# A change to a kernel

A Trainium2 kernel in raw Bass. Each change is traced through the code before it is run; then its result is given, and at the end why.

## The inputs

From the reference program:

~~~python
kernel_name = 'mk_cond_seq_d4_seqx_r4_7ec04a'
~~~

The reference program's inputs, by name, type and shape:

~~~text
x: float32 [4, 512, 256]
condB_gatescore: float32 [4]
itok_B_0_15: int32 [4]
itok_B_0_7: int32 [4]
itok_B_34_63: int32 [4]
fside_Bx16xSxS_0: float32 [4, 16, 512, 512]
mask_Bx1xSxS_bk0: bool [4, 1, 512, 512]
L0_cond_Wq: float32 [256, 256]
L0_cond_bq: float32 [256]
L0_cond_Wk: float32 [256, 256]
L0_cond_bk: float32 [256]
L0_cond_Wv: float32 [256, 256]
L0_cond_bv: float32 [256]
L0_cond_Wo: float32 [256, 256]
L0_cond_bo: float32 [256]
L0_cond_W1: float32 [256, 1024]
L0_cond_b1: float32 [1024]
L0_cond_W2: float32 [1024, 256]
L0_cond_b2: float32 [256]
L0_cond_gamma1: float32 [256]
L0_cond_beta1: float32 [256]
L0_cond_gamma2: float32 [256]
L0_cond_beta2: float32 [256]
L1_cond_down_W: float32 [64, 256]
L1_cond_down_b: float32 [64]
L1_cond_up_W: float32 [256, 64]
L1_cond_up_b: float32 [256]
L1_cond_expert_W: float32 [16, 64, 64]
L1_cond_expert_b: float32 [16, 64]
L1_cond_domain_emb: float32 [16, 64]
L1_cond_ln_gamma: float32 [256]
L1_cond_ln_beta: float32 [256]
L2_cond_Wi: float32 [8, 256, 1024]
L2_cond_bi: float32 [8, 1024]
L2_cond_Wo: float32 [8, 1024, 256]
L2_cond_bo: float32 [8, 256]
L2_cond_gamma: float32 [8, 256]
L2_cond_beta: float32 [8, 256]
L3_cond_W_ada: float32 [256, 512]
L3_cond_b_ada: float32 [512]
L3_cond_Wq: float32 [256, 256]
L3_cond_bq: float32 [256]
L3_cond_Wk: float32 [256, 256]
L3_cond_bk: float32 [256]
L3_cond_Wv: float32 [256, 256]
L3_cond_bv: float32 [256]
L3_cond_Wo: float32 [256, 256]
L3_cond_bo: float32 [256]
L3_cond_W1: float32 [256, 1024]
L3_cond_b1: float32 [1024]
L3_cond_W2: float32 [1024, 256]
L3_cond_b2: float32 [256]
L3_cond_g2: float32 [256]
L3_cond_beta2: float32 [256]
~~~

## The kernel

This version passes the check below. Parts that the changes do not touch are left out, as marked.

~~~python
from contextlib import ExitStack
import concourse.bass as bass
from concourse import mybir
P = 128
B, S, D, F = 4, 512, 256, 1024
H, DH = 16, 16
NT = S // P
ND = D // P
NF = F // P
A = 64
E16, E8 = 16, 8
GH = 4
HH = H // 2
UNITS = H * NT
QUADS = UNITS // GH
BATCH = 4 * GH
BATCHES = UNITS // BATCH
PT_RING = 8
ROW_RING = 32
BIAS_RING = 6
NEG = -1e30
PARTS_Q = 5
PARTS_K = 3
STACK = [(0, 2, 0, 0), (2, 3, 1, 0), (5, 3, 2, 0)]
ALU = mybir.AluOpType
ACT = mybir.ActivationFunctionType
AX_X = mybir.AxisListType.X
F32 = mybir.dt.float32
BF16 = mybir.dt.bfloat16
I32 = mybir.dt.int32
U8 = mybir.dt.uint8
TWO_PI = 6.283185307179586
PI_HI = 6.28125
PI_MID = round((TWO_PI - PI_HI) * 2 ** 23) / 2 ** 23
PI_LO = TWO_PI - PI_HI - PI_MID
PI_LIMIT = 3.1415925
ROUND = 12582912.0
RSQRT_MAGIC = 1597463007.0
ATTENTIONS = [(0, 0), (1, 0), (2, 0), (0, 1), (3, 0), (1, 1), (2, 1), (3, 1)]
ATT = {sl: a for a, sl in enumerate(ATTENTIONS)}
ALL_UNITS = UNITS * len(ATTENTIONS)
BIASED = {a: n for n, a in enumerate(a for a, (_, l) in enumerate(ATTENTIONS) if l == 1)}
TURN_LAG = 2
ACT_LAG = 3
BIAS_AT = 3
VEC_LAG = 3
SUM_AT = 17
VALUES_AT = 8
SPREAD_AT = 21
SPREAD_COPY_AT = 22
NORM_AT = 23
EVENTS = []
SLOTS = 4
RSQRT_STEPS = 4 + 3 * 3
def at(tick, engine, step, *args):
    EVENTS.append((tick, engine, step, args))
def plan_norm(t, s, k):
    for i in range(2):
        at(t + i, "v", "stats", s, k, i)
    for i in range(RSQRT_STEPS):
        at(t + 2 + i // SLOTS, f"v{i % SLOTS}", "rsqrt", s, k, i)
    for i in range(2):
        if k in (3, 4, 5):
            at(t + 3 + i, "v", "apply", s, k, i)
            at(t + 5 + i, "v", "apply_late", s, k, i)
        else:
            at(t + 5, "v", "apply", s, k, i)
    if k == 1:
        at(t + 6, "p", "res_l0", s)
    if k == 6:
        at(t + 6, "p", "res_l3", s)
def plan_turn(t, s, k):
    at(t, "pe", "turn_tokens", s, k)
    at(t + 1, "v", "feature_half", s, k)
    at(t + 1, "a", "feature_half", s, k)
# ... lines 76 to 78 left out
            u = t + 6 * c
            at(u + i % 2, "pe", "qk", s, l, i)
            at(u + 1, "a", "hi", s, l, i)
            at(u + 2, "v", "rest", s, l, i)
            at(u + 3, "a", "mid", s, l, i)
            at(u + 4, "v", "lo", s, l, i)
            at(u + 4, "sp", "parts", s, l, i)
    at(t + 2, "pe", "v", s, l, 0)
    at(t + 3, "v", "v", s, l, 0)
    at(t + 4, "pe", "v", s, l, 1)
    at(t + 5, "v", "v", s, l, 1)
def plan_ffn(t, s, f):
    for j, (dt, da) in enumerate(zip((0, 0, 1, 3, 4, 5, 7, 8), (1, 1, 1, 5, 5, 5, 8, 8))):
        at(t + dt, "pe", "hidden", s, f, j)
        at(t + da, "a", "gelu", s, f, j)
    for i in range(NT):
        at(t + 9 + i, "pe", "ff_out", s, f, i)
    at(t + 11, "v", "ff_add", s, f, 0)
    at(t + 13, "v", "ff_add", s, f, 1)
def plan_out(t, s, l):
    for i in range(2):
        at(t + i, "pe", "project", s, l, i)
        at(t + i + 1, "v", "residual", s, l, i)
def qkv0(t, s):
    plan_turn(t, s, 0)
    plan_qkv(t + 3, s, 0)
def block0(t, s):
    plan_turn(t, s, 1)
    plan_ffn(t + 3, s, 0)
    t += 17
    at(t, "pe", "turn_expert", s)
    plan_turn(t, s, 2)
    at(t + 1, "v", "expert", s)
    at(t + 3, "pe", "down", s)
    at(t + 3, "a", "down", s)
    at(t + 5, "pe", "expert", s)
    at(t + 5, "a", "expert", s)
    at(t + 6, "pe", "up", s)
    at(t + 6, "v", "up_add", s, 0)
    at(t + 7, "v", "up_add", s, 1)
def block2(t, s):
    plan_turn(t, s, 3)
    at(t + 1, "p", "res_l2", s)
    plan_ffn(t + 3, s, 1)
def qkv3(t, s):
    plan_turn(t, s, 4)
    plan_qkv(t + 3, s, 1)
def block3(t, s):
    plan_turn(t, s, 5)
    plan_ffn(t + 3, s, 2)
    at(t + 17, "a", "store", s)
def norm(k):
    return lambda t, s: plan_norm(t, s, k)
STACKS_AT = [(-6, 5)] + [(-28, 4)] * 2 + [(-7, 4)] + [(-28, 4)] * 3 + [(-7, 4)]
BESIDE = [
    [(0, norm(0), 1), (6, qkv0, 1), (24, norm(0), 2)],
    [(11, qkv0, 2), (12, norm(1), 0), (23, block0, 0), (48, norm(3), 0), (55, block2, 0), (72, norm(4), 0)],
    [(21, block0, 1), (15, norm(1), 1), (22, norm(5), 0), (46, qkv3, 0), (47, norm(3), 1), (58, block2, 1),
     (54, norm(0), 3), (76, norm(4), 1)],
    [(15, qkv0, 3), (19, norm(1), 2), (27, block0, 2), (28, norm(5), 1), (52, norm(3), 2)],
    [(11, qkv3, 1), (12, norm(6), 0), (23, block2, 2), (40, block3, 0), (41, norm(4), 2), (48, norm(5), 2)],
    [(11, qkv3, 2), (12, norm(1), 3), (23, block0, 3), (48, norm(3), 3)],
    [(11, block2, 3), (12, norm(6), 1), (28, block3, 1), (29, norm(4), 3), (36, norm(5), 3), (45, qkv3, 3)],
    [(9, norm(6), 2), (15, block3, 2)],
    [(9, norm(6), 3), (15, block3, 3)],
]
OUTPUT_AT = [None, 8, 8, 12, 8, 8, 8, 8, 8]
for _a, (_s, _l) in enumerate(ATTENTIONS):
    for _c, _t in enumerate(STACKS_AT[_a]):
        at(UNITS * _a + _t, "a" if _a + _c == 0 else "sp", "stack", _s, _l, _c)
plan_norm(-20, 0, 0)
at(-14, "v", "setup_scale")
qkv0(-14, 0)
at(10, "v", "setup_angles")
at(10, "a", "setup_sin")
at(20, "v", "setup_silu")
at(21, "pe", "setup")
at(22, "v", "setup_weights")
for _a, _stages in enumerate(BESIDE):
    if _a:
        plan_out(UNITS * _a + OUTPUT_AT[_a], *ATTENTIONS[_a - 1])
    for _t, _plan, _s in _stages:
        _plan(UNITS * _a + _t, _s)
def last_tick(engine, step, *args):
    return max(t for t, e, st, a in EVENTS if e == engine and st == step and a[:len(args)] == args)
def first_tick(engine, step, *args):
    return min(t for t, e, st, a in EVENTS if e == engine and st == step and a[:len(args)] == args)
def plan_loads():
    ffns = sorted((first_tick("pe", "hidden", s, f), s, f) for s in range(B) for f in range(3))
    for n, (_, s, f) in enumerate(ffns):
        if n:
            _, s0, f0 = ffns[n - 1]
            at(last_tick("pe", "hidden", s0, f0) + 1, "sp", "w1", s, f)
            at(last_tick("pe", "ff_out", s0, f0) + 1, "sp", "w2", s, f)
        else:
            at(0, "sp", "w1", s, f)
            at(0, "sp", "w2", s, f)
    at(1, "sp", "expert", 0)
    at(24, "sp", "rows", 0)
    at(25, "sp", "bias_first")
    for s in range(1, B):
        at(last_tick("a", "expert", s - 1) + 1, "sp", "expert", s)
        at(last_tick("a", "feature_half", s - 1, 4) + 1, "sp", "rows", s)
plan_loads()
LAST = max(e[0] for e in EVENTS)
FIRST = min(e[0] for e in EVENTS)
def dense_steps(engine):
    steps = {}
    for t, e, step, args in EVENTS:
        if e == engine:
            steps.setdefault(t, []).append((step, args))
    return steps
def order(engine, step, key):
    found = sorted(((t, n, key(args)) for n, (t, e, st, args) in enumerate(EVENTS) if e == engine and st == step),
                   key=lambda x: x[:2])
    out = {}
    for _, _, k in found:
        out.setdefault(k, len(out))
    return out
TURN = order("pe", "turn_tokens", lambda a: a)
NTH = {(s, k): sum(1 for x in TURN if x[1] == k and TURN[x] < n) for (s, k), n in TURN.items()}
FFN = order("pe", "hidden", lambda a: a[:2])
QKV = order("pe", "qk", lambda a: a[:2])
OUTP = order("pe", "project", lambda a: a[:2])
QKV_BEFORE = {sf: sum(1 for t, e, st, a in EVENTS if e == "pe" and st == "qk" and a[2] == 0 and t < t0)
              for t0, sf in sorted((t, a[:2]) for t, e, st, a in EVENTS if e == "pe" and st == "hidden" and a[2] == 0)}
ADAPT = order("pe", "down", lambda a: a[0])
assert QKV == ATT and OUTP == ATT and all(ADAPT[s] == s for s in range(B))
_gelus = {t for t, e, st, a in EVENTS if st == "gelu"}
ON_ACT = [U % 2 == 1 and not {U + ACT_LAG - 1, U + ACT_LAG - 2} & _gelus for U in range(ALL_UNITS)]
COPIES_A = [sum(ON_ACT[:U]) for U in range(ALL_UNITS + 1)]
LOADS_A = 12
LOADS_B = 9 + 2 * 4 + 6 + 3 + 4 + 1
EXPERT_LOADS = 3
ROW_LOADS = 5
BIAS_PAIRS = UNITS // 2 * len(BIASED)
def build(nc, T, out):
    with ExitStack() as ctx:
        def sb(name, shape, dt=F32):
            return ctx.enter_context(nc.sbuf_tensor(name, shape, dt))
        def sem(name):
            return ctx.enter_context(nc.semaphore(name))
# ... lines 221 to 246 left out
        xy = [sb(f"xy{i}", [P, NT, D]) for i in range(B)]
# ... lines 248 to 283 left out
        q_dram = nc.dram_tensor("q_parts", (H, PARTS_Q, DH, S), BF16).ap()
        k_dram = nc.dram_tensor("k_parts", (H, PARTS_K, DH, S), BF16).ap()
        ada_dram = nc.dram_tensor("ada_rows", (B, 2 * D), F32).ap()
        bank = [ctx.enter_context(nc.psum_tensor(f"bank{i}", [P, S], F32)) for i in range(8)]
# ... lines 288 to 332 left out
        g_done = sem("g_done")
        f2_psum = sem("f2_psum")
        ff_done = sem("ff_done")
# ... lines 336 to 341 left out
        stored = sem("stored")
        ctx.enter_context(nc.allow_non_contiguous_dma(reason="vectors of a few hundred elements, features on the partitions"))
        block = ctx.enter_context(nc.Block())
        def unit(U):
            a, u = divmod(U, UNITS)
            l = ATTENTIONS[a][1]
            c, t, e, j = u // (2 * NT * GH), u // (2 * GH) % NT, u // GH % 2, u % GH
            return a, l, c, t, e, j, HH * c + 2 * j + e, (t + 1) * P if l == 0 else S
        def bias_pair(U):
            return (BIASED[U // UNITS] * UNITS + U % UNITS) // 2
        def prob_of(U):
            _, l, _, _, _, _, _, n = unit(U)
            return prob[:, U % 3, 0:n] if l == 0 else bias[:, bias_pair(U) % BIAS_RING, U % 2, :]
        def res_count(s, layer):
            name, n = {0: ("res_l0", 2), 2: ("res_l2", 1), 3: ("res_l3", 1)}[layer]
            total = 0
            for _, _, step, args in sorted((t, i, st, a) for i, (t, e, st, a) in enumerate(EVENTS)
                                           if e == "p" and st.startswith("res")):
                total += NT * (2 if step == "res_l0" else 1)
                if step == name and args[0] == s:
                    return total
        def load_bias(eng, n):
            a = [x for x in BIASED if BIASED[x] == n // (UNITS // 2)][0]
            _, _, _, t, _, _, hd, _ = unit(UNITS * a + n % (UNITS // 2) * 2)
            src = T["fside_Bx16xSxS_0"][ATTENTIONS[a][0], hd:hd + 3:2, t * P:(t + 1) * P, :]
            eng.dma_start(bias[:, n % BIAS_RING, :, :], src.rearrange("h p k -> p h k")).then_inc(bias_in[n % BIAS_RING], 16)
        def stack(eng, s, l, c):
            a, hs = ATT[s, l], slice(c * HH, (c + 1) * HH)
            eng.wait_ge(parts_out[2 * c], 16 * PARTS_Q * (a + 1))
            eng.wait_ge(parts_out[2 * c + 1], 16 * PARTS_K * (a + 1))
            if a:
                eng.wait_ge(s_psum, UNITS * (a - 1) + UNITS // 2 * (c + 1))
            for r, k, q0, k0 in STACK:
                rows = slice(r * DH, (r + k) * DH)
                eng.dma_start(qs[rows, hs, :],
                              q_dram[hs, q0:q0 + k].rearrange("h p d t -> (p d) h t")).then_inc(stack_in[c], 16)
                eng.dma_start(ks[rows, hs, :],
                              k_dram[hs, k0:k0 + k].rearrange("h p d t -> (p d) h t")).then_inc(stack_in[c], 16)
        @block.sync
        def _(sp):
            sp.dma_start(xy[0][:], T["x"][0].rearrange("(t p) d -> p t d", p=P)).then_inc(x_in[0], 16)
            sp.dma_start(norm_w[0][:, 0:2], T["L0_cond_gamma1"].rearrange("(c p) -> p c", p=P)).then_inc(load_a, 16)
            sp.dma_start(norm_w[0][:, 2:4], T["L0_cond_beta1"].rearrange("(c p) -> p c", p=P)).then_inc(load_a, 16)
# ... lines 385 to 393 left out
            for s in range(1, B):
                sp.dma_start(xy[s][:], T["x"][s].rearrange("(t p) d -> p t d", p=P)).then_inc(x_in[s], 16)
            def ffn_source(s, f, part):
                if f == 1:
                    e8 = sp.value_load(idx[0:1, B + s:B + s + 1], min_val=0, max_val=E8 - 1)
                    return T["L2_cond_Wi" if part == 1 else "L2_cond_Wo"][bass.ds(e8, 1)].rearrange("a d f -> (a d) f")
                return T[f"L{0 if f == 0 else 3}_cond_W{part}"]
            def load_w1(s, f):
                n = FFN[s, f]
                if n:
                    sp.wait_ge(f1_psum, NF * n)
                sp.dma_start(w1[:], ffn_source(s, f, 1).rearrange("(c p) n -> p c n", p=P)).then_inc(w1_in, 16)
            def load_w2(s, f):
                n = FFN[s, f]
                if n:
                    sp.wait_ge(f2_psum, 2 * n)
                sp.dma_start(w2[:], ffn_source(s, f, 2).rearrange("(c p) n -> p c n", p=P)).then_inc(w2_in, 16)
            def parts_to_dram(s, l, i):
                a, c, is_k = ATT[s, l], i // 2, i % 2
                hs = slice(c * HH, (c + 1) * HH)
                if a:
                    sp.wait_ge(stack_in[c], 96 * a)
                sp.wait_ge(lo_done, 4 * a + i + 1)
                dram, n = (k_dram, PARTS_K) if is_k else (q_dram, PARTS_Q)
                for j in range(n):
                    sp.dma_start(dram[hs, j].rearrange("h d t -> h (d t)"),
                                 parts[i % 2][:, j % 3, :]).then_inc(parts_out[i], 16)
            def bias_first():
                sp.wait_ge(setup_v, SETUP_V)
                for n in range(BIAS_RING):
                    load_bias(sp, n)
            def expert(s):
                if s:
                    sp.wait_ge(ad_act, 2 * s)
                e16 = sp.value_load(idx[0:1, s:s + 1], min_val=0, max_val=E16 - 1)
                sp.dma_start(exp_w[:], T["L1_cond_expert_W"][bass.ds(e16, 1)].rearrange("a o i -> (a o) i")).then_inc(expert_in, 16)
                sp.dma_start(exp_b[:, 0:1], T["L1_cond_expert_b"][bass.ds(e16, 1)].rearrange("a o -> o a")).then_inc(expert_in, 16)
                sp.dma_start(exp_b[:, 1:2], T["L1_cond_domain_emb"][bass.ds(e16, 1)].rearrange("a o -> o a")).then_inc(expert_in, 16)
            def rows(s):
                if s:
                    sp.wait_ge(hT_a, TURN[s - 1, 4] + 1)
                    sp.wait_ge(hT_v, TURN[s - 1, 4] + 1)
                else:
                    sp.wait_ge(ada_out, 16)
                e8 = sp.value_load(idx[0:1, B + s:B + s + 1], min_val=0, max_val=E8 - 1)
                sp.dma_start(b1[1][:], T["L2_cond_bi"][bass.ds(e8, 1)].rearrange("a (j p) -> p (a j)", p=P)).then_inc(rows_in, 16)
                for j, name in enumerate(["L2_cond_bo", "L2_cond_gamma", "L2_cond_beta"]):
                    sp.dma_start(l2row[:, j, :], T[name][bass.ds(e8, 1)].rearrange("a d -> (a d)").partition_broadcast(P)).then_inc(rows_in, 16)
                sp.dma_start(ada[:], ada_dram[s].partition_broadcast(P)).then_inc(rows_in, 16)
            steps = dense_steps("sp")
            do = {"parts": parts_to_dram, "stack": lambda s, l, c: stack(sp, s, l, c), "w1": load_w1, "w2": load_w2,
                  "expert": expert, "rows": rows, "bias_first": bias_first}
            sp.wait_ge(load_a, 16 * LOADS_A)
            for U in range(FIRST, LAST + 1):
                V = U - BIAS_AT
                if 0 <= V < ALL_UNITS and V % 2 == 1 and V // UNITS in BIASED and bias_pair(V) + BIAS_RING < BIAS_PAIRS:
                    sp.wait_ge(pt_psum, V + 1)
                    load_bias(sp, bias_pair(V) + BIAS_RING)
                for step, args in steps.get(U, []):
                    do[step](*args)
        @block.gpsimd
        def _(pool):
            n_const = [0]
            def const(ins):
                n_const[0] += 1
                ins.then_inc(consts, 1)
                pool.wait_ge(consts, n_const[0])
            const(pool.memset(ident[:], 0.0))
            const(pool.affine_select(out=ident[:], in_=ident[:], compare_op=ALU.not_equal, fill=1.0, base=0,
                                     pattern=[[-1, P]], channel_multiplier=1))
            assert n_const[0] == CONST_IDENT
            def late(dst, src):
                pool.dma_start(dst, src).then_inc(load_b, 16)
# ... lines 467 to 484 left out
            late(gate[:], T["condB_gatescore"].partition_broadcast(P))
            for l, name in enumerate(["L0", "L3"]):
                late(wo[l][:], T[f"{name}_cond_Wo"].rearrange("(c p) n -> p c n", p=P))
                late(bo[l][:], T[f"{name}_cond_bo"].partition_broadcast(P))
# ... lines 489 to 505 left out
            pool.wait_ge(setup_p, 1)
            pool.tensor_scalar(wq[1][:], wq[1][:], 0.25, None, ALU.mult).then_inc(setup_p, 1)
            pool.wait_ge(setup_p, 2)
            pool.tensor_scalar(bqk[1][:, 0:4:2], bqk[1][:, 0:4:2], 0.25, None, ALU.mult).then_inc(setup_p, 1)
            pool.wait_ge(setup_p, 3)
            pool.wait_ge(setup_v, SETUP_ADA)
            pool.dma_start(ada_dram, ada4).then_inc(ada_out, 16)
            pooled = [0]
            def res(ins):
                pooled[0] += 1
                ins.then_inc(res_pool, 1)
            def res_landed():
                pool.wait_ge(res_pool, pooled[0])
            def res_l0(s):
                pool.wait_ge(tok[1], NT * NTH[s, 1] + NT)
                for t in range(NT):
                    res(pool.tensor_tensor(x1[:, t, :], x1[:, t, :], xy[s][:, t, :], ALU.subtract))
                res_landed()
                for t in range(NT):
                    res(pool.tensor_tensor(x1[:, t, :], x1[:, t, :], b2[0][:], ALU.add))
                res_landed()
            def res_l2(s):
                pool.wait_ge(rows_in, 16 * ROW_LOADS * (s + 1))
                pool.wait_ge(t_psum, TURN[s, 3] + 1)
                for t in range(NT):
                    res(pool.tensor_tensor(xy[s][:, t, :], xy[s][:, t, :], l2row[:, 0, :], ALU.add))
                res_landed()
            def res_l3(s):
                pool.wait_ge(tok[5], NT * NTH[s, 5] + NT)
                for t in range(NT):
                    res(pool.tensor_tensor(xy[s][:, t, :], xy[s][:, t, :], b2[1][:], ALU.add))
                res_landed()
            def mask_load(m):
                pool.dma_start(maskraw[:, m % 2, :],
                               T["mask_Bx1xSxS_bk0"][m // NT, 0, m % NT * P:(m % NT + 1) * P, :]).then_inc(mask_in[m % 2], 16)
            def mask_term(m):
                pool.wait_ge(mask_in[m % 2], 16 * (m // 2 + 1))
                for keys in (slice(0, PIECE), slice(PIECE, S)):
                    pool.tensor_scalar(negmask[:, m % NT, keys], maskraw[:, m % 2, keys], NEG, None, ALU.mult).then_inc(mask_neg, 1)
                pool.wait_ge(mask_neg, 2 * (m + 1))
                if m + 2 < NT * B:
                    mask_load(m + 2)
            def mask_pair(n, t):
                pool.wait_ge(bias_in[n % BIAS_RING], 16 * (n // BIAS_RING + 1))
                for i in range(PIECES):
                    keys = slice(i % 2 * PIECE, (i % 2 + 1) * PIECE)
                    b_n = bias[:, n % BIAS_RING, i // 2, keys]
                    pool.tensor_tensor(b_n, b_n, negmask[:, t, keys], ALU.add).then_inc(masked, 1)
                pool.wait_ge(masked, PIECES * (n + 1))
# ... lines 555 to 557 left out
            for U in range(FIRST, LAST + 1):
                V = U + MASK_AHEAD
# ... lines 560 to 567 left out
        def _(act):
            def exponentials(U):
                a, l, c, t, e, j, hd, n = unit(U)
                act.wait_ge(max_done, U + 1)
                if l == 0:
                    if U >= 3:
                        act.wait_ge(pt_psum, U - 2)
                    act.activation(prob_of(U), score_bank[U % 2][:, 0:n], ACT.Exp, bias=mrow[:, U % ROW_RING:U % ROW_RING + 1],
                                   accum_out=rsum[:, U % ROW_RING:U % ROW_RING + 1]).then_inc(p_done, 1)
                else:
                    act.activation(prob_of(U), prob_of(U), ACT.Exp, scale=-1.0, bias=mrow[:, U % ROW_RING:U % ROW_RING + 1],
                                   accum_out=rsum[:, U % ROW_RING:U % ROW_RING + 1]).then_inc(p_done, 1)
            def copy(U):
                a, l, c, t, e, j, hd, n = unit(U)
                act.wait_ge(pt_psum, U + 1)
                if U >= PT_RING:
                    act.wait_ge(ctx_psum, (U - PT_RING) // GH + 1)
                act.activation(pT[:, U % PT_RING, 0:n // P, :],
                               turn_bank[U % 2][:, 0:n].rearrange("p (k q) -> p k q", q=P),
                               ACT.Identity).then_inc(pt_a, 1)
            def spread_copy(p):
                act.wait_ge(spread_psum, p + 1)
                if p:
                    act.wait_ge(ctx_norm, p)
                act.activation(spread[:], ctx_bank[:, 2 * P:4 * P], ACT.Identity).then_inc(spread_done, 1)
            def feature_half(s, k):
                act.wait_ge(t_psum, TURN[s, k] + 1)
                w = {0: 0, 1: 1, 5: 2}.get(k)
                if w is None:
                    act.activation(hT[:, 0, :], dense_bank[0][:], ACT.Identity).then_inc(hT_a, 1)
                else:
                    act.activation(hT[:, 0, :], dense_bank[0][:], ACT.Identity, scale=norm_w[w][:, 0:1],
                                   bias=norm_w[w][:, 2:3]).then_inc(hT_a, 1)
            def hi(s, l, i):
                a = ATT[s, l]
                act.wait_ge(qk_psum, 4 * a + i + 1)
                n = PARTS_K if i % 2 else PARTS_Q
                if i >= 2:
                    act.wait_ge(parts_out[i - 2], 16 * n * (a + 1))
                elif a:
                    act.wait_ge(parts_out[i + 2], 16 * n * a)
                act.activation(parts[i % 2][:, 0, :], dense_bank[QK_BANK[i]][:], ACT.Identity,
                               bias=bqk[l][:, i:i + 1]).then_inc(hi_done, 1)
            def mid(s, l, i):
                act.wait_ge(rest_done, 4 * ATT[s, l] + i + 1)
                act.activation(parts[i % 2][:, 1, :], rest[i % 2], ACT.Identity).then_inc(mid_done, 1)
            def gelu(s, f, j):
                n = FFN[s, f]
                if j == 0:
                    for i in (2, 3):
                        act.wait_ge(parts_out[i], 16 * (PARTS_K if i % 2 else PARTS_Q) * QKV_BEFORE[s, f])
                if f == 1 and j == 0:
                    act.wait_ge(rows_in, 16 * ROW_LOADS * (s + 1))
                act.wait_ge(f1_psum, NF * n + j + 1)
                act.activation(gT[:, j, :], dense_bank[FF_BANK[j]][:], ACT.Gelu_apprx_sigmoid if f == 2 else ACT.Gelu,
                               bias=b1[f][:, j:j + 1]).then_inc(g_done, 1)
            def down(s):
                act.wait_ge(ad_psum, 5 * ADAPT[s] + 2)
                act.activation(aT, dense_bank[0][0:A, :], ACT.Gelu, bias=down_b[:]).then_inc(ad_act, 1)
            def expert(s):
                act.wait_ge(ad_psum, 5 * ADAPT[s] + 3)
                act.wait_ge(ad_wt, 2 * ADAPT[s] + 2)
                act.activation(eT[0:A, :], dense_bank[1][0:A, :], ACT.Identity, bias=exp_b[:, 2:3]).then_inc(ad_act, 1)
            def store(s):
                act.wait_ge(ff_done, 2 * FFN[s, 2] + 2)
                act.dma_start(out[s].rearrange("(t p) d -> p t d", p=P), xy[s][:]).then_inc(stored, 16)
            def setup_sin():
                act.wait_ge(setup_v, SETUP_ANGLES)
                act.activation(sin_t[:, 14:16, :], sin_t[:, 12:14, :], ACT.Sin).then_inc(setup_a, 1)
                act.wait_ge(setup_a, 1)
                act.activation(sin_t[:, 16:18, :], sin_t[:, 14:16, :], ACT.Exp, scale=-1.0).then_inc(setup_a, 1)
            steps = dense_steps("a")
            do = {"feature_half": feature_half, "stack": lambda s, l, c: stack(act, s, l, c), "hi": hi, "mid": mid, "gelu": gelu, "down": down, "expert": expert,
                  "store": store, "setup_sin": setup_sin}
            act.wait_ge(load_a, 16 * LOADS_A)
            act.wait_ge(setup_v, SETUP_SCALE)
            for U in range(FIRST, max(LAST + 1, ALL_UNITS + NORM_AT)):
                V = U - ACT_LAG
                if 0 <= V < ALL_UNITS and ON_ACT[V]:
                    copy(V)
                if 0 <= U < ALL_UNITS:
                    exponentials(U)
                V = U - SPREAD_COPY_AT
                if 0 <= V < ALL_UNITS and V % BATCH == 0:
                    spread_copy(V // BATCH)
                if U == 16:
                    act.wait_ge(load_b, 16 * LOADS_B)
                    act.wait_ge(setup_p, 3)
                for step, args in steps.get(U, []):
                    do[step](*args)
            act.wait_ge(stored, 16 * B)
        @block.vector
        def _(v):
            n_setup = [0]
            def step(ins):
                n_setup[0] += 1
                ins.then_inc(setup_v, 1)
                v.wait_ge(setup_v, n_setup[0])
            count = [0]
            def link(ins):
                count[0] += 1
                ins.then_inc(vec, 1)
                v.wait_ge(vec, count[0])
            r = lambda i: sin_t[:, i, :]
            def setup_scale():
                v.wait_ge(load_a, 16 * LOADS_A)
                step(v.tensor_scalar(wq[0][:], wq[0][:], 0.25, None, ALU.mult))
                step(v.tensor_scalar(bqk[0][:, 0:4:2], bqk[0][:, 0:4:2], 0.25, None, ALU.mult))
                assert n_setup[0] == SETUP_SCALE
            def setup_angles():
                v.wait_ge(setup_p, 1)
                step(v.tensor_scalar(r(2), r(0), 0.01, None, ALU.mult))
                step(v.scalar_tensor_tensor(out=r(3), in0=r(2), scalar=-64.0, in1=r(0), op0=ALU.mult, op1=ALU.add))
                step(v.scalar_tensor_tensor(out=r(4), in0=r(2), scalar=-32.0, in1=r(3), op0=ALU.mult, op1=ALU.add))
                step(v.scalar_tensor_tensor(out=r(5), in0=r(2), scalar=-4.0, in1=r(4), op0=ALU.mult, op1=ALU.add))
                step(v.scalar_tensor_tensor(out=r(1), in0=r(5), scalar=0.01, in1=r(2), op0=ALU.mult, op1=ALU.add))
                step(v.tensor_scalar(r(2), r(1), 4000.0, None, ALU.mult))
                step(v.tensor_scalar(r(3), r(2), freq, None, ALU.mult))
                for i, quarter in ((0, 0.0), (1, 0.25)):
                    step(v.tensor_scalar(r(4), r(3), 1.0 / TWO_PI, quarter, ALU.mult, ALU.add))
                    step(v.tensor_scalar(r(5), r(4), ROUND, None, ALU.add))
                    step(v.tensor_scalar(r(6), r(5), ROUND, None, ALU.subtract))
                    step(v.scalar_tensor_tensor(out=r(7), in0=r(6), scalar=-PI_HI, in1=r(3), op0=ALU.mult, op1=ALU.add))
                    step(v.scalar_tensor_tensor(out=r(8), in0=r(6), scalar=-PI_MID, in1=r(7), op0=ALU.mult, op1=ALU.add))
                    step(v.scalar_tensor_tensor(out=r(9), in0=r(6), scalar=-PI_LO, in1=r(8), op0=ALU.mult, op1=ALU.add))
                    step(v.tensor_scalar(r(10), r(9), quarter * TWO_PI, PI_LIMIT, ALU.add, ALU.min))
                    step(v.tensor_scalar(r(12 + i), r(10), -PI_LIMIT, None, ALU.max))
                assert n_setup[0] == SETUP_ANGLES
            def setup_silu():
                v.wait_ge(setup_a, 2)
                step(v.tensor_scalar(sin_t[:, 18:20, :], sin_t[:, 16:18, :], 1.0, None, ALU.add))
                step(v.reciprocal(sin_t[:, 20:22, :], sin_t[:, 18:20, :]))
                step(v.tensor_tensor(sin_t[:, 22:24, :], sin_t[:, 20:22, :], sin_t[:, 14:16, :], ALU.mult))
                assert n_setup[0] == SETUP_SILU
            def setup_weights():
                v.wait_ge(setup_t, 3)
                step(v.tensor_tensor(ada4, dense_bank[0][0:B, :], b_ada, ALU.add))
                step(v.tensor_scalar(ada4[:, 0:D], ada4[:, 0:D], 1.0, None, ALU.add))
                assert n_setup[0] == SETUP_ADA
                step(v.tensor_copy(down_t[:], dense_bank[1][:, 0:ND * A].rearrange("p (c a) -> p c a", a=A)))
                step(v.tensor_copy(up_t[0:A, :], dense_bank[2][0:A, 0:D]))
                assert n_setup[0] == SETUP_V
            def state(s, k):
                return x1 if k == 1 else xy[s]
            def stats_of(s, k, i):
                if k == 0:
                    v.wait_ge(x_in[s], 16)
                for t in (2 * i, 2 * i + 1):
                    count[0] += 1
                    v.bn_stats(stats[:, t, :], state(s, k)[:, t, :]).then_inc(vec, 1)
# ... lines 718 to 743 left out
            def norm_rows(k):
                return {3: (ln1[:, 0, :], ln1[:, 1, :]), 4: (l2row[:, 1, :], l2row[:, 2, :]),
                        5: (ada[:, 0:D], ada[:, D:2 * D])}[k]
# ... lines 747 to 773 left out
            def feature_half(s, k):
                v.wait_ge(t_psum, TURN[s, k] + 1)
                w = {0: 0, 1: 1, 5: 2}.get(k)
                if w is None:
                    v.tensor_copy(hT[:, 1, :], dense_bank[1][:]).then_inc(hT_v, 1)
                else:
                    v.tensor_scalar(hT[:, 1, :], dense_bank[1][:], norm_w[w][:, 1:2], norm_w[w][:, 3:4],
                                    ALU.mult, ALU.add).then_inc(hT_v, 1)
            def rest_of(s, l, i):
                v.wait_ge(hi_done, 4 * ATT[s, l] + i + 1)
                v.scalar_tensor_tensor(out=rest[i % 2], in0=dense_bank[QK_BANK[i]][:], scalar=bqk[l][:, i:i + 1],
                                       in1=parts[i % 2][:, 0, :], op0=ALU.add, op1=ALU.subtract).then_inc(rest_done, 1)
            def lo(s, l, i):
                v.wait_ge(mid_done, 4 * ATT[s, l] + i + 1)
                v.tensor_tensor(parts[i % 2][:, 2, :], rest[i % 2], parts[i % 2][:, 1, :],
                                ALU.subtract).then_inc(lo_done, 1)
            def values_out(s, l, i):
                a = ATT[s, l]
                if a < 2:
                    v.wait_ge(consts, CONSTS)
                v.wait_ge(v_psum, 2 * a + i + 1)
                for t in (2 * i, 2 * i + 1):
                    v.tensor_tensor(va[a % 2][:, t, :, 0:3:2, :],
                                    dense_bank[V_BANK[i]][:, (t % 2) * D:(t % 2 + 1) * D].rearrange("p (h e d) -> p h e d", e=2, d=DH),
                                    bv[l][:].rearrange("p (h e d) -> p h e d", e=2, d=DH), ALU.add).then_inc(v_done, 1)
            def pairs(psum):
                return psum[:].rearrange("p (t d) -> p t d", d=D)
            def residual(s, l, i):
                v.wait_ge(wo_psum, 2 * ATT[s, l] + i + 1)
                tt = slice(2 * i, 2 * i + 2)
                dst = xy[s] if l else x1
                link(v.tensor_tensor(dst[:, tt, :], pairs(dense_bank[i]), xy[s][:, tt, :], ALU.add))
                v.tensor_tensor(dst[:, tt, :], dst[:, tt, :], bo[l][:].unsqueeze(1).broadcast_to([P, 2, D]),
                                ALU.add).then_inc(wo_done, 1)
                v.wait_ge(wo_done, 2 * ATT[s, l] + i + 1)
            def ff_add(s, f, i):
                n, tt = FFN[s, f], slice(2 * i, 2 * i + 2)
                if i == 0:
# ... lines 812 to 814 left out
                dst = xy[s] if f else x1
                v.tensor_tensor(dst[:, tt, :], psum, dst[:, tt, :], ALU.add).then_inc(ff_done, 1)
                v.wait_ge(ff_done, 2 * n + i + 1)
                if f == 0:
                    for t in (2 * i, 2 * i + 1):
                        v.scalar_tensor_tensor(out=xy[s][:, t, :], in0=x1[:, t, :], scalar=gate[:, s:s + 1],
                                               in1=xy[s][:, t, :], op0=ALU.mult, op1=ALU.add).then_inc(tok[2], 1)
                        v.wait_ge(tok[2], NT * NTH[s, 2] + t + 1)
            def expert(s):
                v.wait_ge(ad_psum, 5 * ADAPT[s] + 1)
                v.tensor_copy(exp_wt[:], dense_bank[2][0:A, 0:A]).then_inc(ad_wt, 1)
                v.wait_ge(expert_in, 16 * EXPERT_LOADS * (s + 1))
                v.tensor_tensor(exp_b[:, 2:3], exp_b[:, 0:1], exp_b[:, 1:2], ALU.add).then_inc(ad_wt, 1)
            def up_add(s, i):
                v.wait_ge(ad_psum, 5 * ADAPT[s] + 4 + i)
                tt = slice(2 * i, 2 * i + 2)
                v.tensor_tensor(xy[s][:, tt, :], pairs(dense_bank[UP_BANK[i]]), xy[s][:, tt, :], ALU.add).then_inc(up_done, 1)
                v.wait_ge(up_done, 2 * ADAPT[s] + i + 1)
            def maxima(U):
                a, l, c, t, e, j, hd, n = unit(U)
                m = mrow[:, U % ROW_RING:U % ROW_RING + 1]
                if l == 0:
                    v.wait_ge(s_psum, U + 1)
                    v.tensor_reduce(m, score_bank[U % 2][:, 0:n], AX_X, ALU.max, negate=True).then_inc(max_done, 1)
                else:
                    if j % 2 == 0:
                        v.wait_ge(masked, PIECES * (bias_pair(U) + 1))
                    v.wait_ge(s_psum, U + 1)
                    v.tensor_tensor_reduce(out=prob_of(U), in0=score_bank[U % 2][:], in1=prob_of(U), scale=-1.0,
                                           scalar=3e38, op0=ALU.add, op1=ALU.min, accum_out=m).then_inc(max_done, 1)
            def copy(U):
                a, l, c, t, e, j, hd, n = unit(U)
                v.wait_ge(pt_psum, U + 1)
                if U >= PT_RING:
                    v.wait_ge(ctx_psum, (U - PT_RING) // GH + 1)
                v.tensor_copy(pT[:, U % PT_RING, 0:n // P, :],
                              turn_bank[U % 2][:, 0:n].rearrange("p (k q) -> p k q", q=P)).then_inc(pt_v, 1)
            def invert(p):
                u = BATCH * p % ROW_RING
                v.wait_ge(p_done, BATCH * (p + 1))
                link(v.reciprocal(rinv[:].rearrange("p (t j e) -> p t e j", e=2, j=GH),
                                  rsum[:, u:u + BATCH].rearrange("p (t e j) -> p t e j", e=2, j=GH)))
                if p:
                    v.wait_ge(spread_psum, p)
                v.tensor_copy(rwide[:].rearrange("p t (h r) -> p (t h) r", r=DH),
                              rinv[:].unsqueeze(2).broadcast_to([P, BATCH, DH])).then_inc(inv_done, 1)
            def normalize(p):
                a, b = divmod(p, BATCHES)
                c, t = b // 2, b % 2 * 2
                if b == 0 and a:
                    v.wait_ge(wo_psum, 2 * a)
                v.wait_ge(spread_done, p + 1)
                v.tensor_tensor(ctxn[:, c, t * P:(t + 2) * P], ctx_bank[:, 0:2 * P], spread[:], ALU.mult).then_inc(ctx_norm, 1)
# ... lines 868 to 873 left out
            def slot(i, U):
                for name, args in small[i].get(U, []):
                    do[name](*args)
            for U in range(FIRST, max(LAST + 1, ALL_UNITS + NORM_AT + 1)):
                slot(0, U)
                V = U - VEC_LAG
# ... lines 880 to 885 left out
                V = U - SUM_AT
                if 0 <= V < ALL_UNITS and V % BATCH == 0:
                    invert(V // BATCH)
                V = U - NORM_AT
# ... lines 890 to 897 left out
        def _(pe):
            def dense_banks_free(upto):
# ... lines 900 to 902 left out
                if upto["ffn"]:
                    pe.wait_ge(ff_done, 2 * upto["ffn"])
                if upto["out"]:
                    pe.wait_ge(wo_done, 2 * upto["out"])
# ... lines 907 to 912 left out
            def turn_tokens(s, k):
                dense_banks_free(issued)
                src = h if k in (0, 1, 5) else xy[s]
                for t in range(NT):
                    pe.wait_ge(tok[k], NT * NTH[s, k] + t + 1)
                    for c in range(ND):
                        mm = pe.transpose(dense_bank[c][:, t * P:(t + 1) * P], src[:, t, c * P:(c + 1) * P], ident[:])
                mm.then_inc(t_psum, 1)
                issued["turn"] += 1
            def hT_ready(s, k):
                pe.wait_ge(hT_a, TURN[s, k] + 1)
                pe.wait_ge(hT_v, TURN[s, k] + 1)
            def qk(s, l, i):
                if i == 0:
                    hT_ready(s, 0 if l == 0 else 4)
                if l == 0 and i == 0:
                    pe.wait_ge(load_a, 16 * LOADS_A)
                    pe.wait_ge(setup_v, SETUP_SCALE)
                if l == 1 and i == 0:
                    pe.wait_ge(setup_p, 3)
                if i == 2:
# ... lines 934 to 942 left out
            def v_rows(s, l, i):
                if i:
                    pe.wait_ge(rest_done, 4 * ATT[s, l] + 2)
                for t in (2 * i, 2 * i + 1):
                    for c in range(ND):
                        mm = pe.matmul(dense_bank[V_BANK[i]][:, (t % 2) * D:(t % 2 + 1) * D], hT[:, c, t * P:(t + 1) * P],
                                       wv[l][:, c, :], start=c == 0, stop=c == ND - 1)
                mm.then_inc(v_psum, 1)
            def project(s, l, i):
                if i == 0:
                    dense_banks_free(issued)
                    pe.wait_ge(ctx_norm, BATCHES * (ATT[s, l] + 1))
                for t in (2 * i, 2 * i + 1):
                    for c in range(ND):
                        mm = pe.matmul(dense_bank[i][:, (t % 2) * D:(t % 2 + 1) * D], ctxn[:, c, t * P:(t + 1) * P],
                                       wo[l][:, c, :], start=c == 0, stop=c == ND - 1)
                mm.then_inc(wo_psum, 1)
                if i == 1:
                    issued["out"] += 1
            def hidden(s, f, j):
                n = FFN[s, f]
                if j == 0:
                    hT_ready(s, (1, 3, 5)[f])
                    pe.wait_ge(w1_in, 16 * (n + 1))
                if j >= 3:
                    pe.wait_ge(g_done, NF * n + j - 2)
                for c in range(ND):
                    mm = pe.matmul(dense_bank[FF_BANK[j]][:], w1[:, c, j * P:(j + 1) * P], hT[:, c, :],
                                   start=c == 0, stop=c == ND - 1)
                mm.then_inc(f1_psum, 1)
            def ff_out(s, f, t):
                n = FFN[s, f]
                if t == 0:
                    pe.wait_ge(w2_in, 16 * (n + 1))
                for j in range(NF):
                    if t == 0 and j in (0, 6, 7):
                        pe.wait_ge(g_done, NF * n + max(6, j + 1))
                    mm = pe.matmul(dense_bank[FF_OUT_BANK[t // 2]][:, (t % 2) * D:(t % 2 + 1) * D],
                                   gT[:, j, t * P:(t + 1) * P], w2[:, j, :], start=j == 0, stop=j == NF - 1)
                if t % 2:
                    mm.then_inc(f2_psum, 1)
                if t == NT - 1:
                    issued["ffn"] += 1
            def turn_expert(s):
                pe.wait_ge(expert_in, 16 * EXPERT_LOADS * (s + 1))
                pe.wait_ge(ff_done, 2 * FFN[s, 0] + 2)
                pe.transpose(dense_bank[2][0:A, 0:A], exp_w[:], ident[0:A, 0:A]).then_inc(ad_psum, 1)
            def down(s):
                hT_ready(s, 2)
                if not ADAPT[s]:
                    pe.wait_ge(setup_v, SETUP_V)
                for c in range(ND):
                    mm = pe.matmul(dense_bank[0][0:A, :], down_t[:, c, :], hT[:, c, :], start=c == 0, stop=c == ND - 1)
                mm.then_inc(ad_psum, 1)
            def expert(s):
                pe.wait_ge(ad_act, 2 * ADAPT[s] + 1)
                pe.wait_ge(ad_wt, 2 * ADAPT[s] + 1)
                pe.matmul(dense_bank[1][0:A, :], exp_wt[:], aT, start=True, stop=True).then_inc(ad_psum, 1)
            def up(s):
                pe.wait_ge(ad_act, 2 * ADAPT[s] + 2)
                for t in range(NT):
                    mm = pe.matmul(dense_bank[UP_BANK[t // 2]][:, (t % 2) * D:(t % 2 + 1) * D], eT[:, t * P:(t + 1) * P],
                                   up_t[:], start=True, stop=True)
                    if t % 2:
                        mm.then_inc(ad_psum, 1)
                issued["up"] += 1
# ... lines 1009 to 1021 left out
            def scores(U):
                a, l, c, t, e, j, hd, n = unit(U)
                if U % (UNITS // 2) == 0:
                    pe.wait_ge(stack_in[hd // HH], 96 * (a + 1))
                if U >= 2:
                    pe.wait_ge(p_done if unit(U - 2)[1] == 0 else max_done, U - 1)
                mm = pe.matmul(score_bank[U % 2][:, 0:n], qs[:, hd, t * P:(t + 1) * P], ks[:, hd, 0:n],
                               start=True, stop=l == 1)
                if l == 0:
                    mm = pe.matmul(score_bank[U % 2][:, n - P:n], identb[:], causal[:], start=False, stop=True)
                mm.then_inc(s_psum, 1)
            def copied(U):
                pe.wait_ge(pt_v, U - COPIES_A[U])
                if COPIES_A[U]:
                    pe.wait_ge(pt_a, COPIES_A[U])
            def turn(U):
                a, l, c, t, e, j, hd, n = unit(U)
                pe.wait_ge(p_done, U + 1)
                if U >= 2:
                    copied(U - 1)
                for k in range(n // P):
                    mm = pe.transpose(turn_bank[U % 2][:, k * P:(k + 1) * P], prob_of(U)[:, k * P:(k + 1) * P], ident[:])
                mm.then_inc(pt_psum, 1)
# ... lines 1045 to 1058 left out
            def spread_sums(p):
                pe.wait_ge(inv_done, p + 1)
                if p:
                    pe.wait_ge(spread_done, p)
                for w in range(2):
                    mm = pe.transpose(ctx_bank[:, (2 + w) * P:(3 + w) * P], rwide[:, w, :], ident[:])
                mm.then_inc(spread_psum, 1)
# ... lines 1066 to 1069 left out
            for U in range(FIRST, max(LAST + 1, ALL_UNITS + NORM_AT + 1)):
# ... lines 1071 to 1074 left out
                V = U - TURN_LAG
                if 0 <= V < ALL_UNITS:
                    turn(V)
                V = U - VALUES_AT
                if 0 <= V < ALL_UNITS and V % GH == 0:
                    values(V // GH)
                V = U - SPREAD_AT
# ... lines 1082 to 1085 left out
QK_BANK = (2, 0, 1, 2)
V_BANK = (1, 0)
FF_BANK = (2, 0, 1, 2, 0, 1, 2, 0)
FF_OUT_BANK = (1, 2)
UP_BANK = (2, 0)
MASK_AHEAD = 4
PIECES = 4
PIECE = S // 2
CONST_IDENT = 2
CONSTS = CONST_IDENT + 7
SETUP_SCALE = 2
SETUP_ANGLES = SETUP_SCALE + 5 + 2 + 2 * 8
SETUP_SILU = SETUP_ANGLES + 3
SETUP_ADA = SETUP_SILU + 2
SETUP_V = SETUP_ADA + 2
_NAMES = ["x", "condB_gatescore", "itok_B_0_15", "itok_B_0_7", "itok_B_34_63", "fside_Bx16xSxS_0", "mask_Bx1xSxS_bk0"]
# ... lines 1102 to 1105 left out
def kernel(**inputs):
# ... lines 1107 to 1115 left out
    T = {n: nc.dram_tensor("in_" + n, a.shape, mybir.dt.from_np(a.dtype), kind="ExternalInput").ap()
         for n, a in arrays.items()}
    out = nc.dram_tensor("out_0", (B, S, D), F32, kind="ExternalOutput").ap()
# ... lines 1119 to 1122 left out
~~~

## The check

Each version is built for the chip and then run in the instruction-level simulator with its race detector on. The run must end, and the outputs must be finite and agree with the reference within bounds. A version can fail by a data race, a semaphore race, a deadlock, NaN or inf, wrong values, a read of memory that it has not written, or a refusal by the build. The simulator fills memory that was never written with NaN and refuses most reads of bytes that still belong to an earlier tile.

## Change 1, to the kernel above

~~~diff
--- before.py
+++ after.py
@@ -88,13 +88,13 @@
     at(t + 4, "pe", "v", s, l, 1)
     at(t + 5, "v", "v", s, l, 1)
 def plan_ffn(t, s, f):
-    for j, (dt, da) in enumerate(zip((0, 0, 1, 3, 4, 5, 7, 8), (1, 1, 1, 5, 5, 5, 8, 8))):
+    for j, (dt, da) in enumerate(zip((0, 1, 2, 4, 5, 6, 8, 9), (3, 3, 3, 7, 7, 7, 10, 10))):
         at(t + dt, "pe", "hidden", s, f, j)
         at(t + da, "a", "gelu", s, f, j)
-    for i in range(NT):
-        at(t + 9 + i, "pe", "ff_out", s, f, i)
-    at(t + 11, "v", "ff_add", s, f, 0)
-    at(t + 13, "v", "ff_add", s, f, 1)
+    for i in range(2 * NT):
+        at(t + 11 + i, "pe", "ff_out", s, f, i // 2, i % 2)
+    at(t + 15, "v", "ff_add", s, f, 0)
+    at(t + 19, "v", "ff_add", s, f, 1)
 def plan_out(t, s, l):
     for i in range(2):
         at(t + i, "pe", "project", s, l, i)
@@ -105,7 +105,7 @@
 def block0(t, s):
     plan_turn(t, s, 1)
     plan_ffn(t + 3, s, 0)
-    t += 17
+    t += 23
     at(t, "pe", "turn_expert", s)
     plan_turn(t, s, 2)
     at(t + 1, "v", "expert", s)
@@ -132,17 +132,16 @@
 STACKS_AT = [(-6, 5)] + [(-28, 4)] * 2 + [(-7, 4)] + [(-28, 4)] * 3 + [(-7, 4)]
 BESIDE = [
     [(0, norm(0), 1), (6, qkv0, 1), (24, norm(0), 2)],
-    [(11, qkv0, 2), (12, norm(1), 0), (23, block0, 0), (48, norm(3), 0), (55, block2, 0), (72, norm(4), 0)],
-    [(21, block0, 1), (15, norm(1), 1), (22, norm(5), 0), (46, qkv3, 0), (47, norm(3), 1), (58, block2, 1),
-     (54, norm(0), 3), (76, norm(4), 1)],
-    [(15, qkv0, 3), (19, norm(1), 2), (27, block0, 2), (28, norm(5), 1), (52, norm(3), 2)],
-    [(11, qkv3, 1), (12, norm(6), 0), (23, block2, 2), (40, block3, 0), (41, norm(4), 2), (48, norm(5), 2)],
-    [(11, qkv3, 2), (12, norm(1), 3), (23, block0, 3), (48, norm(3), 3)],
-    [(11, block2, 3), (12, norm(6), 1), (28, block3, 1), (29, norm(4), 3), (36, norm(5), 3), (45, qkv3, 3)],
-    [(9, norm(6), 2), (15, block3, 2)],
+    [(11, qkv0, 2), (12, norm(1), 0), (23, block0, 0), (54, norm(3), 0), (61, block2, 0)],
+    [(20, norm(4), 0), (27, norm(5), 0), (34, norm(1), 1), (35, qkv3, 0), (46, block0, 1), (48, norm(0), 3)],
+    [(14, norm(3), 1), (15, qkv0, 3), (21, norm(1), 2), (27, block2, 1), (50, norm(4), 1), (50, block0, 2), (57, norm(5), 1)],
+    [(17, norm(3), 2), (18, qkv3, 1), (24, norm(6), 0), (30, block2, 2), (53, norm(4), 2), (53, block3, 0), (60, norm(5), 2)],
+    [(13, qkv3, 2), (15, norm(1), 3), (25, block0, 3), (56, norm(3), 3), (63, block2, 3)],
+    [(22, norm(4), 3), (29, norm(5), 3), (36, norm(6), 1), (37, qkv3, 3), (50, block3, 1)],
+    [(13, norm(6), 2), (19, block3, 2)],
     [(9, norm(6), 3), (15, block3, 3)],
 ]
-OUTPUT_AT = [None, 8, 8, 12, 8, 8, 8, 8, 8]
+OUTPUT_AT = [None, 8, 19, 12, 16, 11, 21, 10, 8]
 for _a, (_s, _l) in enumerate(ATTENTIONS):
     for _c, _t in enumerate(STACKS_AT[_a]):
         at(UNITS * _a + _t, "a" if _a + _c == 0 else "sp", "stack", _s, _l, _c)
@@ -970,18 +969,19 @@
                     mm = pe.matmul(dense_bank[FF_BANK[j]][:], w1[:, c, j * P:(j + 1) * P], hT[:, c, :],
                                    start=c == 0, stop=c == ND - 1)
                 mm.then_inc(f1_psum, 1)
-            def ff_out(s, f, t):
+            def ff_out(s, f, t, part):
                 n = FFN[s, f]
-                if t == 0:
+                if t == 0 and part == 0:
                     pe.wait_ge(w2_in, 16 * (n + 1))
-                for j in range(NF):
-                    if t == 0 and j in (0, 6, 7):
-                        pe.wait_ge(g_done, NF * n + max(6, j + 1))
+                    pe.wait_ge(g_done, NF * n + 6)
+                for j in range(NF // 2 * part, NF // 2 * (part + 1)):
+                    if t == 0 and j in (6, 7):
+                        pe.wait_ge(g_done, NF * n + j + 1)
                     mm = pe.matmul(dense_bank[FF_OUT_BANK[t // 2]][:, (t % 2) * D:(t % 2 + 1) * D],
                                    gT[:, j, t * P:(t + 1) * P], w2[:, j, :], start=j == 0, stop=j == NF - 1)
-                if t % 2:
+                if part and t % 2:
                     mm.then_inc(f2_psum, 1)
-                if t == NT - 1:
+                if part and t == NT - 1:
                     issued["ffn"] += 1
             def turn_expert(s):
                 pe.wait_ge(expert_in, 16 * EXPERT_LOADS * (s + 1))
~~~

### Trace

1. The hunks, in order.
 - `plan_ffn`: new ticks for `hidden`, `gelu`, `ff_out` and `ff_add`. It touches the dense banks (`FF_BANK`, `FF_OUT_BANK`), `gT`, and `f1_psum`, `g_done`, `f2_psum`, `ff_done`. `ff_out` gets a fifth argument, `part`.
 - `block0`: the adapter offset goes from 17 to 23.
 - `BESIDE`: all stages from attention 1 on are moved. `OUTPUT_AT` moves the `project` steps.
 - `ff_out`: each token tile is split into two halves of 4 matmuls. The waits on `w2_in` and `g_done` and the increment of `f2_psum` become conditional on `part`.

2. Do the halves accumulate rightly? Part 0 runs j = 0..3 with `start=j == 0`, and part 1 runs j = 4..7 with `stop=j == NF - 1`. For t=0 the bank is 1, columns 0:256. Between the halves PE issues attention work in the score, turn and ctx banks, plus any dense step of that tick. The dense windows listed in step 5 put nothing else in there. For t=1, `start` clears the bits of bank 1, as the Trainium skill's PSUM page describes, but t=0 is already complete and its data is left alone. The accumulation is sound.

3. Are the `g_done` waits enough? Part 0 of t=0 waits for `NF * n + 6`, so gelu 5, the last reader of bank 1, is done. Part 1 reaches j=6 and waits for 7, then j=7 and waits for 8. Bank 2 is first written at t=2, after gelu 6 is known done. The `hidden` waits: j=3 at t+4 needs 1 gelu (t+3), j=6 at t+8 needs 4 (t+7), and j=7 at t+9 needs 5 (t+7). All of these producers have earlier ticks.

4. The `f2_psum` count: `part and t % 2` is true at (1,1) and (3,1), so 2 per FFN, matching `2 * n` in `load_w2`. `ff_add` 0 has tick t+15 after the increment at t+14, and `ff_add` 1 has t+19 after t+18. `last_tick("pe", "ff_out", s0, f0)` compares only a prefix, so the added argument does not hurt it.

5. The absolute dense schedule (UNITS = 64) from tick 87 to tick 458, with the last vector step of each block:
 - block0(0) 87..117, block2(0) 125..147, out(0-th of s1) 147, qkv3(0) 163, block0(1) 174..204, out 204, qkv0(3) 207, block2(1) 219..241.
 - block0(2) 242..272, out 272, qkv3(1) 274, block2(2) 286..308, block3(0) 309..331, out 331, qkv3(2) 333.
 - block0(3) 345..375, block2(3) 383..405, out 405, qkv3(3) 421, block3(1) 434..456, out 458.

 Norms are at least 7 ticks apart. For `h`: `norm(0)` of s=3 applies at 181, after the turn at 174, and `norm(6)` of s=0 applies at 285, after the turn at 242. No new overlap appears.

6. Does `rows(s)` still come before its user? It waits for turn 4 of s-1, at 163, 274 and 333. block2(1), (2) and (3) are at 219, 286 and 383, so that closes.

7. Several `project` steps now share a tick with the vector step they wait for (147, 204, 272, 331, 405). Whether PE issues `scores(U)` before its dense steps is in left-out lines. Those vector steps need only PE work of the same tick's `scores` or earlier. This point stays open and is not relied upon. `dense_banks_free` is also partly left out.

8. Which consumer of `ff_done` was not moved? `block3` is in no hunk. It keeps `plan_ffn(t + 3, s, 2)` and `at(t + 17, "a", "store", s)`. The store does `act.wait_ge(ff_done, 2 * FFN[s, 2] + 2)`, which needs `ff_add` 1. Before the change that add had tick t+3+13 = t+16, one before the store. Now it has t+3+19 = t+22, five after the store. The question is whether ACT can sit in that wait while the producer gets there.

9. By hand for block3(0), t = 309:
 - `gelu` ends at 322.
 - `ff_out` has ticks 323..330: (2,1) at 328, (3,0) at 329, (3,1) at 330. `ff_add` 1 has tick 331.
 - `store` has tick 326 on ACT. In that loop `exponentials(U)` comes before the steps, so exp(326) is issued and then ACT stands in the wait. exp(327) comes after it on the same stream.

10. PE at tick 329 has `V = U - TURN_LAG` = 327 and calls `turn(327)`, whose first line is `pe.wait_ge(p_done, U + 1)`, so 328. Only exp(327) can bring `p_done` to 328, and it is behind the store's wait. `ff_out(0, 2, 3, 1)` has tick 330, so it follows `turn(327)` in PE's stream wherever the dense steps sit within a tick. Its increment of `f2_psum` never comes.

11. Can `ff_done` reach its value some other way? It is incremented only in `ff_add` on the vector engine, once per i, and waits of the same form keep the count exact. The sum for i=1 needs the bank 2 result of t=3, which is not issued. The vector wait for it lies in the left-out lines. Independently, the vector engine stops too: attention 5 is l=1, and `maxima(330)` waits for `s_psum` 331 from a PE step behind tick 329, while `ff_add` 1 is in tick 331. So the cycle does not depend on the unseen line.

12. Could the units at 327 be outside the attention range? ALL_UNITS = 64 * 8 = 512, so both `0 <= V < ALL_UNITS` tests hold. The same shape recurs for block3(1) at 434 and block3(2) at 467. Only block3(3) at 527 is past the exponentials.

13. Do earlier ACT steps have a similar fault? `down` and `expert` keep their offsets relative to the moved t in `block0`, and their producers have earlier ticks. Nothing earlier is seen to be wrong.

14. Weighing: the split matmuls, counts and moved norms hold. The cycle is ACT at the store of s=0 waiting for `ff_done`, vector waiting for PE, and PE in `turn(327)` waiting for `p_done` from ACT. It follows from program order and holds on every schedule. The same-tick waits of step 7 would give the same kind of failure if they failed at all. The forecast is a hang.

Verdict before the run: it deadlocks (chance of passing: 3 in 100).

### Result

The version deadlocked.

~~~text
DeadlockException: Deadlock detected!
simulate(): machine quiescent with 11 timeline(s) still parked — deadlock:
  Core 0: ACT waits for DVE, DVE waits for PE, PE waits for ACT.
  Core 0: ACT is stuck at I-3678 (DMACopy, kernel.py:632): ff_done (Sem164) is 13 and must be >= 14. DVE I-7006 (TensorTensor, kernel.py:815) would add 1, but comes 6 instructions after I-6999, where DVE is stuck; 10 more instructions would add to it.
  Core 0: DVE is stuck at I-6999 (CustomDveAnt, kernel.py:842): s_psum (Sem148) is 330 and must be >= 331. PE I-13278 (Matmult, kernel.py:1028) would add 1, but comes 9 instructions after I-13268, where PE is stuck; 181 more instructions would add to it.
  Core 0: PE is stuck at I-13268 (EventSemaphore, just before kernel.py:1043): p_done (Sem150) is 327 and must be >= 328. ACT I-3680 (Activation, kernel.py:577) would add 1, but comes 1 instruction after I-3678, where ACT is stuck; 184 more instructions would add to it.
  Core 0: PL is stuck at I-1380 (TensorTensor, kernel.py:552): bias_in5 (Sem124) is 96 and m
~~~

## Trying a fix

Step 8 found this fault. ACT's stop at I-3678 is that `store` of s=0, with `ff_done` 13 of 14; steps 9 to 11 match DVE's `s_psum` 330 of 331 and PE's `p_done` 327 of 328. A repair must put `store` after `ff_add` 1's tick; shortening `plan_ffn` would undo the split.

~~~diff
--- before.py
+++ after.py
@@ -127,5 +127,5 @@
     plan_turn(t, s, 5)
     plan_ffn(t + 3, s, 2)
-    at(t + 17, "a", "store", s)
+    at(t + 23, "a", "store", s)
 def norm(k):
     return lambda t, s: plan_norm(t, s, k)
~~~

For s=0 the `store` moves to tick 332, after `ff_add` 1 at 331, so exp(327) is no longer behind it and PE can leave `turn(327)`. The count of `ff_done` and the data stored do not change, and `LAST` becomes 550 from block3(3) at 527. The risk is a second fault after tick 326 that the hang hid, such as `project` sharing tick 331 with `ff_add` 1; the same pattern at 147 was already passed, so a pass is likely. Chance of passing: 89 in 100.

The patched version passed the check.

The run confirms that `store` at t+23 ends the deadlock and that the shared tick 331 hides no second one; the patched version was not run on a chip. It cures the fault: the wait on `ff_done` stays, now behind its producer's tick, and no order is added. It gives up no part of the change. The try's claim that a repair must put `store` after the tick of `ff_add` 1 is stricter than the fault asks: the wait has only to stand behind the ACT work that the producer's chain needs, of which the run names exp(327). The tick could instead be taken from `last_tick("v", "ff_add", s, 2) + 1`, so that it would follow `plan_ffn`; `def last_tick` would then have to move above the loop over `BESIDE`, which calls `block3` before that definition is reached.

## Why change 1 failed

The rule comes from the code and the run: a wait blocks everything later in its engine's stream, so it may not be issued ahead of a producer whose chain needs that later work. In the passing kernel the producer had tick t+16 and the store t+17, and that placement, written as a constant in `block3`, kept the wait behind the work it needed.

A chip would hang too: the Trainium skill's overview gives each engine its own instruction stream, joined to the others only by semaphores, and its hang-debugging page lists unsatisfiable waits as a cause.

The trace in hindsight. Steps 8 to 11 decided it, and they hold. Step 13 is false in "their producers have earlier ticks": `at(t + 3, "pe", "down", s)` and `at(t + 3, "a", "down", s)` share a tick, as do the PE and ACT `expert` steps at t+5. The conclusion there survives, since the offsets are unchanged and the patched version passes. Step 1 is false in "all stages from attention 1 on are moved": `(11, qkv0, 2)`, `(12, norm(1), 0)`, `(23, block0, 0)` and `(15, qkv0, 3)` keep their ticks, and so does the last line, with `(9, norm(6), 3)` and `(15, block3, 3)`. The ticks of step 5 are computed from the new table, so nothing rests on that slip. Step 1 is also false in "a fifth argument": in `def ff_out(s, f, t, part)`, `part` is the fourth, and nothing rests on that either. The doubt of step 7, over left-out lines, is settled for the simulator: the shared ticks of `project` do not deadlock there. The recurrences named in step 12 for block3(1) and block3(2) were not reached in the failing version.

To carry over. When a static schedule stretches one stage, recompute the tick of every step that waits on its results, including steps placed by a caller's own constant. A blocking wait is a deadlock when its producer's chain needs work that stands behind the wait in the same engine's stream.
